# A change to a kernel

A Trainium2 kernel in raw Bass. Each change is traced through the code before it is run; then its result is given, and at the end why.

## The inputs

From the reference program:

~~~python
kernel_name = 'mk_flamingo_gated_d1_seqx_r4_f1eb8e'
~~~

The reference program's inputs, by name, type and shape:

~~~text
x: float32 [4, 1024, 256]
ctx_1024: float32 [4, 77, 256]
mask_Bx1xSxS2_if1: int32 [4, 1, 1024, 77]
g_xattn: float32 [1]
g_ffn: float32 [1]
L0_xattn_w_q: float32 [256, 256]
L0_xattn_b_q: float32 [256]
L0_xattn_w_k: float32 [256, 256]
L0_xattn_b_k: float32 [256]
L0_xattn_w_v: float32 [256, 256]
L0_xattn_b_v: float32 [256]
L0_xattn_w_o: float32 [256, 256]
L0_xattn_b_o: float32 [256]
L0_ffn_gate_w: float32 [4, 256]
L0_ffn_eg: float32 [4, 688, 256]
L0_ffn_eu: float32 [4, 688, 256]
L0_ffn_ed: float32 [4, 256, 688]
L0_ffn_sg: float32 [688, 256]
L0_ffn_su: float32 [688, 256]
L0_ffn_sd: float32 [256, 688]
~~~

## The kernel

This version passes the check below. Parts that the changes do not touch are left out, as marked.

~~~python
import concourse.bass as bass
from concourse import mybir
from contextlib import ExitStack
fp32 = mybir.dt.float32
f32r = mybir.dt.float32r
i32 = mybir.dt.int32
u8 = mybir.dt.uint8
ALU = mybir.AluOpType
ACT = mybir.ActivationFunctionType
AX = mybir.AxisListType
P = 128
B, S, H = 4, 1024, 256
SK = 77
NH, DH = 16, 16
N = B * S
NT = N // P
UT = 2
NU = NT // UT
UB = NU // B
KC = H // P
HH = NH // 2
HW = HH * SK
CH = 5
PW = CH * P
# ... lines 25 to 30 stand in the diff
FH = FF // 2
GU_CUTS = ((0, 512), (512, 1024), (1024, 2 * FF))
GUB = len(GU_CUTS)
FT = FF - (FC - 1) * P
LO_AT = P // 2
NS = (N * TOPK + E * (P - 1)) // P
PASSES = ((0, 0), (0, 1), (1, 0))
XR = 6
NE = N * TOPK // P
EG = 8
# ... lines 41 to 47 left out
def pair_chunk(pair):
    return pair * 2 * SK // P
def value_pieces():
    for m in range(KC):
        for hh in range(HH):
            k = 0
            while k < SK:
                row = hh * SK + k
                n = min(SK - k, P - row % P)
# ... lines 57 to 70 left out
def flamingo(nc, x, ctx_in, mask, g_x, g_f, w_q, b_q, w_k, b_k, w_v, b_v, w_o, b_o,
# ... lines 72 to 79 left out
    AT = [SB0, SB0 + E * GU1 + GAP]
# ... lines 81 to 88 left out
    ident = rest.sb("ident", [P, P])
# ... lines 90 to 94 left out
def load_matrix(eng, v, raw, s_raw, q):
    n, kind = q // 3, "gud"[q % 3]
    src = v["e" + kind][n]
    if kind == "d":
        eng.dma_start(raw[:, 0:KC * FF].rearrange("p (c i) -> p c i", i=FF),
                      src.rearrange("(c p) i -> p c i", p=P)).then_inc(s_raw, 16)
    else:
        full = (FC - 1) * P
        eng.dma_start(raw[:, 0:(FC - 1) * H].rearrange("p (c h) -> p c h", h=H),
                      src[0:full, :].rearrange("(c p) h -> p c h", p=P)).then_inc(s_raw, 16)
        eng.dma_start(raw[0:FF - full, (FC - 1) * H:FC * H], src[full:FF, :]).then_inc(s_raw, 16)
def routed(nc, v, sem, place, banks):
    ident, wgu, wd, expert_of, slots, slot_id = (v[k] for k in (
        "ident", "wgu", "wd", "expert_of", "slots", "slot_id"))
# ... lines 109 to 114 left out
    get_at, add_at = ([sb(f"{n}_at{k}", [P, 1], i32) for k in range(2)] for n in ("get", "add"))
# ... lines 116 to 149 left out
    def on_gpsimd(pool, s_rows_out):
        gather = gathers(pool)
        def add(j, k):
# ... lines 153 to 158 left out
            pool.indirect_dma_start(out, bass.IndirectOffsetOnAxis(add_at[k][:, :], 0),
                                    yout[k][:, :], None, compute_op=ALU.add).then_inc(s_add, 16)
        gather(2, 0)
        for j in range(2):
# ... lines 163 to 166 left out
            add(j, j)
        with pool.Fori(1, (NS - 3) // 2) as h:
            for k in range(2):
                gather(2 * h + k + 3, 1 - k)
                add(2 * h + k, k)
        for j in range((NS - 3) // 2 * 2, NS):
            if j + 3 < NS:
                gather(j + 3, 1 - j % 2)
            add(j, j % 2)
        pool.wait_ge(s_add, 16 * NS)
    def x_high(act):
        def x_hi(j):
            act.wait_ge(s_xT, j + 1)
            wait(act, s_gu, j)
            act.activation(fxT[0][:, :, :], p_x[:, 0:KC * P].rearrange("p (c t) -> p c t", t=P),
                           ACT.Copy).then_inc(s_xhi, 1)
        return x_hi
    def on_scalar(act, down_high):
        x_hi = x_high(act)
        def step(j, k):
# ... lines 187 to 198 left out
            act.activation(hT[0][:, 0:4, :], p_h[0][:, :].rearrange("p (c t) -> p c t", t=P), ACT.Copy)
            act.activation(hT[0][:, 4:FC, :], p_h[1][:, 0:2 * P].rearrange("p (c t) -> p c t", t=P),
                           ACT.Copy).then_inc(s_hhi, 1)
# ... lines 202 to 204 left out
    def x_low(dve):
        def x_lo(j):
            dve.wait_ge(s_xhi, j + 1)
            nc.vector.tensor_tensor(fxT[1][:, :, :], p_x[:, 0:KC * P].rearrange("p (c t) -> p c t", t=P),
                                    fxT[0][:, :, :], ALU.subtract).then_inc(s_xlo, 1)
# ... lines 210 to 212 left out
    def on_vector(dve, down_low):
        x_lo = x_low(dve)
        def result(j, k):
            dve.wait_ge(s_y, j + 1)
            wait(dve, s_add, 16 * (j - 1))
            nc.vector.tensor_scalar(yout[k][:, :], p_y[:, 0:H], slots[:, bass.ds(j, 1)], None,
                                    ALU.mult).then_inc(s_yo, 1)
        def step(j, k):
# ... lines 221 to 223 left out
            nc.vector.tensor_tensor(hid[:, 0:FF], p_gu[:, FF:2 * FF], sil[:, :], ALU.mult).then_inc(s_hid, 1)
            nc.vector.tensor_tensor(hid[:, (FC - 1) * P + LO_AT:(FC - 1) * P + LO_AT + FT],
                                    p_gu[:, 2 * FF - FT:2 * FF], sil[:, FF - FT:FF], ALU.mult).then_inc(s_dup, 1)
# ... lines 227 to 236 left out
            nc.vector.tensor_tensor(hT[1][:, 0:4, :], p_h[0][:, :].rearrange("p (c t) -> p c t", t=P),
                                    hT[0][:, 0:4, :], ALU.subtract)
            nc.vector.tensor_tensor(hT[1][:, 4, :], p_h[1][:, 0:P], hT[0][:, 4, :], ALU.subtract)
            nc.vector.tensor_tensor(hT[0][LO_AT:P, FC - 1, :], p_h[1][LO_AT:P, P:2 * P],
                                    hT[0][LO_AT:P, FC - 1, :], ALU.subtract).then_inc(s_hlo, 1)
# ... lines 242 to 245 left out
    def rows_T(pe):
        def x_T(j, k):
            pe.wait_ge(s_gat[k], 16 * (j // 2 + 1))
            wait(pe, s_xlo, j)
            for c in range(KC):
                last = nc.tensor.transpose(p_x[:, c * P:(c + 1) * P], xin[k][:, c * P:(c + 1) * P], ident[:, :])
            last.then_inc(s_xT, 1)
        return x_T
    def on_tensor(pe):
# ... lines 255 to 276 left out
        def hidden_T(j):
            pe.wait_ge(s_hid, j + 1)
            wait(pe, s_hlo, j)
            for c in range(FC):
                if c == FC - 1:
                    pe.wait_ge(s_dup, j + 1)
                last = nc.tensor.transpose(p_h[c // 4][:, (c % 4) * P:(c % 4 + 1) * P], hid[:, c * P:(c + 1) * P],
                                           ident[:, :])
# ... lines 285 to 314 left out
def attend_share_route(nc, v):
    ident, tgf, xf, out, AT, GU1, WD1, rest = (v[k] for k in ("ident", "tgf", "xf", "out", "AT", "GU1", "WD1", "rest"))
# ... lines 317 to 323 left out
    with st:
# ... lines 325 to 335 left out
        vblk = sb("vblk", [P, 2, KC * HH, 2 * DH])
# ... lines 337 to 345 left out
        kTs = [sb(f"kT_{s}", [P, KC, B * SK], f32r) for s in ("hi", "lo")]
        xnT = sb("xnT", [P, 2, KC, UT * P])
        sb = Home(nc, AT[3], AT[3] + 2 * WD1).sb
        vall = sb("vall", [SK, B, H])
        wq = sb("wq", [P, KC, H])
        wo = sb("wo", [P, KC, H])
        kT = sb("kT", [P, KC, B * SK])
        mask_in = sb("mask_in", [P, 2, UT, SK], i32)
# ... lines 354 to 367 left out
        ctx_sb = pro.sb("ctx_sb", [SK, B, H])
        pro = Home(nc, rest.at, rest.at + 6144)
        hT = [sb("shT_hi", [P, FC, UT * P], f32r)]
        ctxT = pro.sb("ctxT", [P, KC, B * SK])
        wk = pro.sb("wk", [P, KC, H])
# ... lines 373 to 375 left out
        bv = pro.sb("bv", [SK, H])
        gw_sb = pro.sb("gw_sb", [E, H])
# ... lines 378 to 386 left out
        gwT = sb("gwT", [P, KC, CG])
        bk = sb("bk", [P, KC])
# ... lines 389 to 392 left out
        blind = sb("blind", [P, 2, UT, SK], i32)
# ... lines 394 to 434 left out
        p_s = ps("p_s", [P, 4, 512])
        p_t = ps("p_t", [P, 512])
        p_m = ps("p_m", [P, 512])
        p_f = [ps(f"p_f{k}", [P, 512]) for k in range(2)]
        s_ctx, s_wk, s_wv, s_wq, s_wo, s_gw, s_bias, s_tgb, s_init = (sem(n) for n in (
            "s_ctx", "s_wk", "s_wv", "s_wq", "s_wo", "s_gw", "s_bias", "s_tgb", "s_init"))
# ... lines 441 to 447 left out
        (s_id, s_own, s_zero, s_vzero, s_wpad, s_tail, s_const, s_ctxps, s_ctxT, s_gwps, s_gwT, s_kps, s_kT,
         s_khi, s_klo, s_vps, s_vall, s_kbhi, s_kblo, s_kbnext, s_tg, s_tgh, s_bog, s_z) = (sem(n) for n in (
             "s_id s_own s_zero s_vzero s_wpad s_tail s_const s_ctxps s_ctxT s_gwps s_gwT s_kps s_kT "
             "s_khi s_klo s_vps s_vall s_kbhi s_kblo s_kbnext s_tg s_tgh s_bog s_z").split())
# ... lines 452 to 466 left out
        late = routed(nc, v, sem, {"ring": ring, "rows": (rows_at_home, rows_at_home + 16384)},
                      (p_s[:, 0:GUB, :].rearrange("p b n -> p (b n)"), p_m, p_f, p_t))
# ... lines 469 to 480 left out
        def cols(ap, n=UT):
            return ap.rearrange("p (c t) -> p c t", c=n)
        wide_f = [p_f[0], p_s[:, 2, :], p_s[:, 3, :], p_f[1]]
        def bank_at(use, n):
            return wide_f[use % 4] if n >= LATE else p_f[use % 2]
# ... lines 486 to 489 left out
        def e_bank(G):
            if G >= LAST3 + 2 * len(GU):
                return (p_t, p_s[:, 3, :])[(G - LAST3) % 2]
            if G >= LAST3:
                return (p_s[:, 0, :], p_s[:, 1, :], p_t, p_f[0], p_s[:, 2, :])[(G - LAST3) % 5]
            return p_s[:, G % 2, :]
# ... lines 496 to 500 left out
        def w_pieces(w, k, j, c0, cn, bank):
            whole = min(cn, FC - 1 - c0) * P
            if c0 + cn < FC:
                yield w[:, k, j * SGU + c0 * P:j * SGU + c0 * P + whole], bank[:, 0:whole]
            elif j == 0:
                yield w[:, k, c0 * P:FF], bank[:, 0:FF - c0 * P]
            else:
                yield w[:, k, SGU + c0 * P:SGU + c0 * P + whole], bank[:, 0:whole]
                yield w[:, k, LAST_UP:LAST_UP + FT], bank[:, whole:whole + FT]
# ... lines 510 to 521 left out
        def e_part(G, s):
            e, kind, k, c0, cn = e_group(G)
            bank = e_bank(G)
            if kind == "d":
                return (ewd[s][:, e * FC + c0:e * FC + c0 + cn, :],
                        bank[:, 0:cn * H].rearrange("p (c h) -> p c h", h=H))
            o = 0 if kind == "g" else FF
            w = min((c0 + cn) * P, FF) - c0 * P
            return ewgu[s][:, e * KC + k, o + c0 * P:o + c0 * P + w], bank[:, 0:w]
# ... lines 531 to 536 left out
        def _(sp):
            def load_x(n):
                if n >= XR:
                    sp.wait_ge(s_x1st[n % XR], 16 * (n // XR))
                    sp.wait_ge(s_xn, n - XR + 1)
                sp.dma_start(xr[:, n % XR, :, :], x_u[:, n, :, :]).then_inc(s_x[n % XR], 16)
# ... lines 543 to 545 left out
            def place_values(b, part, parts):
                sp.wait_ge(s_vall, 2)
                sp.wait_ge(s_vzero, 1)
                wait(sp, s_PV, UB * (b - 1))
                for m, hh, k0, k1, c, r0 in list(value_pieces())[part::parts]:
# ... lines 551 to 553 left out
                    sp.dma_start(vblk[r0:r0 + k1 - k0, b % 2, at, hh % 2 * DH:(hh % 2 + 1) * DH],
                                 vall[k0:k1, b, h * DH:(h + 1) * DH],
# ... lines 556 to 569 left out
            def load_x1(n):
                sp.wait_ge(s_x1st[n % XR], 16 * (n // XR + 1))
                wait(sp, s_y, n - 1)
                sp.dma_start(x1in[:, n % 2, :, :].rearrange("p t h -> p (t h)"), x1_d[n]).then_inc(s_x1in[n % 2], 16)
            def store_y(n):
                sp.wait_ge(s_y, n + 1)
                sp.dma_start(o_u[:, n, :, :], yout[:, n % 2, :, :]).then_inc(s_out[n % 2], 16)
            def expert_matrix(q):
                if q < 2:
                    sp.wait_ge(s_wtr, PER)
# ... lines 580 to 588 stand in the diff
            load_x(1)
            sp.dma_start(gw_sb[:, :], v["gate_w"]).then_inc(s_gw, 16)
            load_mask(1)
            full = (FC - 1) * P
            for k, kind in enumerate("gu"):
                src = v["s" + kind]
                sp.dma_start(raw[k][:, 0:(FC - 1) * H].rearrange("p (c h) -> p c h", h=H),
                             src[0:full, :].rearrange("(c p) h -> p c h", p=P)).then_inc(s_sraw[kind], 16)
                sp.dma_start(raw[k][0:FT, (FC - 1) * H:FC * H], src[full:FF, :]).then_inc(s_sraw[kind], 16)
            sp.dma_start(wo[:, :, :], v["w_o"].rearrange("(c p) d -> p c d", p=P)).then_inc(s_wo, 16)
            for n in range(2, 4):
                load_x(n)
# ... lines 601 to 604 left out
            def step(i):
                if i >= 1 and has(i + 3):
                    load_x(i + 3)
# ... lines 608 to 634 left out
                if i > 0 and (i - 1) // UB + 1 < B:
# ... lines 636 to 656 left out
        def _(pool):
            def rstd(n, k, s_mv, s_ve, s_pw, s_rs, s_used):
# ... lines 659 to 661 left out
                pool.tensor_tensor(rs[k][:, par, :], mv[k][:, par, :, 1], epst[:, :], ALU.add).then_inc(s_ve, 1)
                pool.tensor_tensor(nb[k][:, par, :], mv[k][:, par, :, 0], minus[:, :], ALU.mult).then_inc(s_ve, 1)
# ... lines 664 to 666 left out
                pool.tensor_tensor(nb[k][:, par, :], nb[k][:, par, :], rs[k][:, par, :], ALU.mult).then_inc(s_rs, 1)
# ... lines 668 to 671 left out
            def residual_bias(n):
# ... lines 673 to 676 left out
                pool.tensor_tensor(u, u, bog[:, :].unsqueeze(1).broadcast_to([P, UT, H]), ALU.add).then_inc(s_xb, 1)
            def normalise(n, j):
                t, m = j % 2, j // 2
                pool.wait_ge(s_rec, 4 * n + j + 1)
                pr_ = prob[n % 2][t][:, m * PW:m * PW + HW].rearrange("p (h k) -> p h k", k=SK)
                pool.tensor_tensor(pr_, pr_, rinv[:, t, m * HH:(m + 1) * HH].unsqueeze(2).broadcast_to([P, HH, SK]),
                                   ALU.mult).then_inc(s_P, 1)
            def key_block(b, s, m, done):
                return pool.tensor_tensor(
                    kblk[s][:, b % 2, m * HW:(m + 1) * HW].rearrange("p (h k) -> p h k", h=HH),
                    kTs[s][:, m, b * SK:(b + 1) * SK].unsqueeze(1).broadcast_to([P, HH, SK]),
                    own[:, :].unsqueeze(2).broadcast_to([P, HH, SK]), ALU.mult).then_inc(done, 1)
            def xn_lo(n):
# ... lines 690 to 692 left out
                pool.tensor_tensor(xns[1][:, n % 2, :, :], xin[:, n % 2, :, :], xns[0][:, n % 2, :, :],
                                   ALU.subtract).then_inc(s_xnlo, 1)
            def h_lo(n, c):
                pool.wait_ge(s_hhi, FC * n + c + 1)
                wait(pool, s_D, n)
                pool.tensor_tensor(hT[1][:, c, :], hid[:, c, :], hT[0][:, c, :], ALU.subtract).then_inc(s_hlo, 1)
            pool.memset(ident[:, :], 0.0).then_inc(s_id, 1)
            pool.memset(own[:, :], 1.0).then_inc(s_own, 1)
            pool.memset(half[:, :], -0.5).then_inc(s_const, 1)
            pool.memset(epst[:, :], EPS).then_inc(s_const, 1)
            pool.memset(minus[:, :], -1.0).then_inc(s_const, 1)
            pool.wait_ge(s_id, 1)
            pool.affine_select(out=ident[:, :], in_=ident[:, :], compare_op=ALU.not_equal, fill=1.0,
                               base=0, pattern=[[-1, P]], channel_multiplier=1).then_inc(s_id, 1)
            pool.wait_ge(s_own, 1)
            pool.affine_select(out=own[:, :], in_=own[:, :], compare_op=ALU.is_ge, fill=0.0,
                               base=0, pattern=[[-DH, HH]], channel_multiplier=1).then_inc(s_own, 1)
            pool.wait_ge(s_own, 2)
# ... lines 711 to 718 stand in the diff
                key_block(0, 1, m, s_kblo)
            rstd1(1)
            for s in range(2):
                pool.memset(swgu[s][:, :, FF:LAST_UP].bitcast(fp32), 0.0).then_inc(s_wpad, 1)
            pool.memset(gwT[:, :, :], 0.0).then_inc(s_gwT, 1)
            pool.memset(tail[:, :, :], 0.0).then_inc(s_wpad, 1)
            pool.memset(hT[0][:, FC - 1, :].bitcast(fp32), 0.0).then_inc(s_wpad, 1)
            residual_bias(0)
            pool.memset(zeros[:, :], 0.0).then_inc(s_z, 1)
            def down_tail():
                pool.wait_ge(s_wpad, 4)
                pool.wait_ge(s_sraw["d"], 16)
                src = raw[0][:, 0:KC * FF].rearrange("p (c i) -> p c i", i=FF)[:, :, FF - FT:FF]
                pool.tensor_copy(tail[:, :, 0:FT], src).then_inc(s_tail, 1)
                pool.tensor_copy(tail[:, :, LO_AT:LO_AT + FT], src).then_inc(s_tail, 1)
            def tails(e):
                q = 3 * e + 2
                pool.wait_ge(s_raw[q % 2], raw_count(q))
                if e == 0:
                    pool.wait_ge(s_wtr, PER)
                else:
                    pool.wait_ge(s_etr, PER * e)
                src = raw[q % 2][:, 0:KC * FF].rearrange("p (c i) -> p c i", i=FF)[:, :, FF - FT:FF]
                pool.tensor_copy(tail[:, :, 0:FT], src).then_inc(s_tail, 1)
                pool.tensor_copy(tail[:, :, LO_AT:LO_AT + FT], src).then_inc(s_tail, 1)
# ... lines 744 to 749 stand in the diff
                pool.wait_ge(s_xn, NU)
                for k in range(XR):
                    pool.wait_ge(s_x1st[k], 16 * len(range(k, NU, XR)))
                pool.memset(below[:, :], 1.0).then_inc(s_pool, 1)
                pool.memset(ones[:, :], 1.0).then_inc(s_consts, 1)
                for k in range(2):
                    pool.memset(fresh[k][:, :], 1.0).then_inc(s_pool, 1)
                pool.wait_ge(s_pool, 3)
                for k, n in enumerate((E, NT)):
                    pool.memset(fresh[k][:, :].rearrange("p (a b) -> p a b", b=n)[:, :, 0], 0.0).then_inc(s_consts, 1)
# ... lines 760 to 853 left out
            def row_ids(g):
# ... lines 855 to 859 left out
                pool.tensor_tensor(at_val[g % 2][:, :, 0, :], at_til[g % 2][:, :, :],
                                   id_cols[:, columns(g)].unsqueeze(2).broadcast_to(shape), ALU.mult).then_inc(s_vid, 1)
            def low_shares(g):
                shape = [P, EG, NSP]
                pool.tensor_tensor(at_val[g % 2][:, :, 2, :], at_til[g % 2][:, :, :],
                                   w_parts[1][:, columns(g)].unsqueeze(2).broadcast_to(shape),
                                   ALU.mult).then_inc(s_vlo, 1)
# ... lines 867 to 952 left out
        def _(act):
# ... lines 954 to 961 left out
            def xT_copy(n):
                act.wait_ge(s_xT, n + 1)
                wait(act, s_q, n)
                act.activation(xT[:, :, :], cols(p_m[:, :]), ACT.Copy).then_inc(s_xTc, 1)
# ... lines 966 to 972 left out
            def exps(n, j, h0=0, h1=HH):
# ... lines 974 to 978 left out
                for h in range(h0, h1):
                    hd = m * HH + h
                    col = (h % 4) * SK
                    last = act.activation(prob[n % 2][t][:, m * PW + h * SK:m * PW + (h + 1) * SK],
                                          p_s[:, 2 * t + h // 4, col:col + SK], ACT.Exp,
# ... lines 984 to 986 left out
            def t_copy(n, g):
                act.wait_ge(s_T, 5 * n + g + 1)
                wait(act, s_PV, n)
                act.activation(pT[:, 2 * g:2 * g + 2, :], cols(p_t[:, :]), ACT.Copy).then_inc(s_Tc, 1)
            def xn_copy(n):
# ... lines 992 to 994 left out
                act.activation(xnT[:, n % 2, :, :], cols(p_m[:, :]), ACT.Copy).then_inc(s_xnc, 1)
            def lg_copy(n):
                act.wait_ge(s_lg, n + 1)
                act.activation(lgT[:, n, :], p_t[:, 0:UT * P // 4], ACT.Copy).then_inc(s_lgc, 1)
            def xn_hi(n):
                act.wait_ge(s_xin[n % 2], 16 * (n // 2 + 1))
                wait(act, s_F, FC * (n - 1))
                act.activation(xns[0][:, n % 2, :, :], xin[:, n % 2, :, :], ACT.Copy).then_inc(s_xnhi, 1)
# ... lines 1003 to 1008 left out
            def h_hi(n, c):
# ... lines 1010 to 1014 left out
                act.activation(hT[0][0:r, c, :], hid[0:r, c, :], ACT.Copy).then_inc(s_hhi, 1)
            def w_hi(w):
                kind, k, c0, cn = w_group(w)
                act.wait_ge(s_wtr, w + 1)
                bank = p_f[w % 2]
                if kind == "d":
                    last = act.activation(swd[0][:, c0:c0 + cn, :], bank[:, :].rearrange("p (c h) -> p c h", h=H),
                                          ACT.Copy)
                else:
                    for dst, src in w_pieces(swgu[0], k, "gu".index(kind), c0, cn, bank):
                        last = act.activation(dst, src, ACT.Copy)
                last.then_inc(s_whi, 1)
            def e_hi(G):
# ... lines 1028 to 1038 left out
                    act.wait_ge(s_F, FC * NU)
                if G == LAST3 + 2 * len(GU):
                    act.wait_ge(s_D, NU)
                dst, src = e_part(G, 0)
                act.activation(dst, src, ACT.Copy).then_inc(s_ehi, 1)
            act.dma_start(bk[:, :], v["b_k"].rearrange("(c p) -> p c", p=P), allow_slow_non_contiguous=True).then_inc(s_bias, 16)
            act.dma_start(bq[:, :], v["b_q"].rearrange("(c p) -> p c", p=P), allow_slow_non_contiguous=True).then_inc(s_bias, 16)
            act.dma_start(bv[:, :], v["b_v"].partition_broadcast(SK)).then_inc(s_bias, 16)
            act.dma_start(tgx[:, :], v["g_x"].partition_broadcast(P), allow_slow_non_contiguous=True).then_inc(s_tgb, 16)
            act.dma_start(tgf[:, :], v["g_f"].partition_broadcast(P), allow_slow_non_contiguous=True).then_inc(s_tgb, 16)
# ... lines 1049 to 1064 stand in the diff
                exps(0, 1)
                xT_copy(1)
                w_hi(0)
                exps(0, 2)
                q_hi(1)
                exps(0, 3, 0, HH // 2)
                w_hi(1)
                w_hi(2)
                normed(2)
                exps(0, 3, HH // 2)
# ... lines 1075 to 1213 left out
            def shares_at(g):
# ... lines 1215 to 1219 left out
                for c in range(EG):
                    col = g * EG + c
                    last = act.activation(at_val[g % 2][:, c, 1, :], at_til[g % 2][:, c, :], ACT.Copy,
# ... lines 1223 to 1389 left out
        def _(dve):
            def settle():
                dve.sem_inc(s_turn, 1)
            def stats(n, src, k, s_bst, s_mv):
                for t in range(UT):
                    last = nc.vector.bn_stats(bst[k][:, t, :], src[:, t, :])
# ... lines 1396 to 1401 left out
            def stats_1(n):
                dve.wait_ge(s_x[n % XR], 16 * (n // XR + 1))
                wait(dve, s_rs1, n - 1)
                settle()
                stats(n, xr[:, n % XR, :, :], 0, s_bst1, s_mv1)
            def attended(n):
# ... lines 1408 to 1410 left out
                nc.vector.scalar_tensor_tensor(out=slot, in0=cols(p_m[:, :]), scalar=tgx[:, :], in1=slot,
                                               op0=ALU.mult, op1=ALU.add).then_inc(s_x1, 1)
            def attention_out(n):
                dve.wait_ge(s_PV, n + 1)
                wait(dve, s_Wo, n)
                nc.vector.tensor_copy(oT[:, :, :], cols(p_m[:, :])).then_inc(s_oT, 1)
            def last_t_copy(n):
# ... lines 1418 to 1420 left out
                nc.vector.tensor_copy(pT[:, 8:10, :], cols(p_t[:, :])).then_inc(s_Tc, 1)
            def normed_2(n):
# ... lines 1423 to 1426 left out
                for t in range(UT):
                    last = nc.vector.scalar_tensor_tensor(
                        out=xn[:, par, t, :], in0=xr[:, n % XR, t, :], scalar=rs[1][:, par, t:t + 1],
                        in1=nb[1][:, par, t:t + 1].broadcast_to([P, H]), op0=ALU.mult, op1=ALU.add)
# ... lines 1431 to 1437 left out
            def q_lo(n):
                dve.wait_ge(s_qhi, n + 1)
                for m in range(KC):
                    last = nc.vector.scalar_tensor_tensor(
                        out=qT[1][:, n % 2, m, :], in0=p_m[:, m * UT * P:(m + 1) * UT * P], scalar=bq[:, m:m + 1],
                        in1=qT[0][:, n % 2, m, :], op0=ALU.add, op1=ALU.subtract)
# ... lines 1444 to 1448 left out
            def half_max(n, j):
# ... lines 1450 to 1454 left out
                sc = p_s[:, 2 * t:2 * t + 2, 0:4 * SK].rearrange("p n (h k) -> p n h k", k=SK)
                shape = [P, 2, 4, SK]
# ... lines 1457 to 1467 left out
            def inner(n, c):
                bank = f_bank(n, c)
                if c < FC - 1:
                    r, up = P, bank[:, UT * P:2 * UT * P]
                else:
                    r, up = FT, bank[LO_AT:LO_AT + FT, 0:UT * P]
                dve.wait_ge(s_th, FC * n + c + 1)
                half_gate = th[0:r, (FC * n + c) % 4, :]
                nc.vector.scalar_tensor_tensor(out=half_gate, in0=half_gate, scalar=1.0, in1=bank[0:r, 0:UT * P],
                                               op0=ALU.add, op1=ALU.mult).then_inc(s_ah, 1)
# ... lines 1478 to 1480 left out
                nc.vector.tensor_tensor(hid[0:r, c, :], up, half_gate, ALU.mult).then_inc(s_hid, 1)
            def last_lo(n):
                dve.wait_ge(s_hhi, FC * (n + 1))
                nc.vector.tensor_tensor(hT[0][LO_AT:LO_AT + FT, FC - 1, :], hid[0:FT, FC - 1, :],
                                        hT[0][0:FT, FC - 1, :], ALU.subtract).then_inc(s_hlast, 1)
            def result(n):
# ... lines 1487 to 1491 left out
                nc.vector.scalar_tensor_tensor(out=yout[:, n % 2, :, :], in0=cols(d_bank(n)[:, :]),
                                               scalar=tgfh[:, :], in1=x1in[:, n % 2, :, :], op0=ALU.mult,
                                               op1=ALU.add).then_inc(s_y, 1)
            def w_lo(w):
                kind, k, c0, cn = w_group(w)
                dve.wait_ge(s_whi, w + 1)
                bank = p_f[w % 2]
                if kind == "d":
                    last = nc.vector.tensor_tensor(swd[1][:, c0:c0 + cn, :], bank[:, :].rearrange("p (c h) -> p c h", h=H),
                                                   swd[0][:, c0:c0 + cn, :], ALU.subtract)
                else:
                    j = "gu".index(kind)
                    for (dst, src), (hi, _) in zip(w_pieces(swgu[1], k, j, c0, cn, bank),
                                                   w_pieces(swgu[0], k, j, c0, cn, bank)):
                        last = nc.vector.tensor_tensor(dst, src, hi, ALU.subtract)
                last.then_inc(s_wlo, 1)
            def e_lo(G):
                dve.wait_ge(s_ehi, G + 1)
                dst, src = e_part(G, 1)
                nc.vector.tensor_tensor(dst, src, e_part(G, 0)[0], ALU.subtract).then_inc(s_elo, 1)
            def key_hi(m):
                nc.vector.tensor_tensor(
                    kblk[0][:, 0, m * HW:(m + 1) * HW].rearrange("p (h k) -> p h k", h=HH),
                    kTs[0][:, m, 0:SK].unsqueeze(1).broadcast_to([P, HH, SK]),
                    own[:, :].unsqueeze(2).broadcast_to([P, HH, SK]), ALU.mult).then_inc(s_kbhi, 1)
            nc.vector.memset(hidden[:, :], -10000.0).then_inc(s_zero, 1)
            for k in range(2):
                for t in range(UT):
# ... lines 1520 to 1542 stand in the diff
                nc.vector.tensor_tensor(vall[:, 2 * k:2 * k + 2, :], cols(p_f[k][0:SK, :]),
                                        bv[:, :].unsqueeze(1).broadcast_to([SK, 2, H]), ALU.add).then_inc(s_vall, 1)
            dve.wait_ge(s_tg, 2)
            nc.vector.tensor_scalar(bog[:, :], bog[:, :], tgx[:, :], None, ALU.mult).then_inc(s_bog, 1)
            nc.vector.tensor_scalar(tgfh[:, :], tgf[:, :], 0.5, None, ALU.mult).then_inc(s_tgh, 1)
            dve.wait_ge(s_tgh, 1)
# ... lines 1549 to 1554 stand in the diff
                half_max(0, 2)
                stats_1(2)
                w_lo(0)
                no_sight(1)
                half_max(0, 3)
                recip(0, 1)
                q_lo(1)
                recip(0, 2)
                w_lo(1)
                w_lo(2)
                half_max(1, 0)
                w_lo(3)
                stats_1(3)
# ... lines 1568 to 1588 left out
                stats_1(4)
# ... lines 1590 to 1603 left out
                stats_1(5)
# ... lines 1605 to 1616 left out
            def even_step(i):
# ... lines 1618 to 1624 left out
                if has(i + 2):
                    stats_1(i + 2)
# ... lines 1627 to 1653 left out
            def odd_step(i):
# ... lines 1655 to 1664 left out
                if has(i + 2):
                    stats_1(i + 2)
# ... lines 1667 to 1700 left out
            def first_of(dst, values, top):
                dve.wait_ge(s_consts, 4)
                link(tt(eq[:, :, :], values, top[:, :].unsqueeze(2).broadcast_to(wide), ALU.is_equal))
                link(nc.vector.tensor_tensor_scan(seen[:, :, :].rearrange("p t e -> p (t e)"), fresh[0][:, :],
                                                  eq[:, :, :].rearrange("p t e -> p (t e)"), 0.0, ALU.mult, ALU.add))
                link(nc.vector.scalar_tensor_tensor(out=dst[:, :, :], in0=seen[:, :, :], scalar=1.0, in1=eq[:, :, :],
                                                    op0=ALU.is_equal, op1=ALU.mult))
            def below_top():
# ... lines 1709 to 1712 left out
                lg = p_s[:, 0:2, :].rearrange("p b (t s) -> p (b t) s", s=CG)[:, :, 0:E]
                link(nc.vector.tensor_reduce(top1[:, :], lg, AX.X, ALU.max))
                tt(ex[:, :, :], lg, top1[:, :].unsqueeze(2).broadcast_to(wide), ALU.subtract).then_inc(s_p, 1)
            def probabilities():
                dve.wait_ge(s_ex, 1)
                link(nc.vector.tensor_reduce(den[:, :], pr[:, :, :], AX.X, ALU.add))
                link(nc.vector.reciprocal(den[:, :], den[:, :]))
                link(tt(pr[:, :, :], pr[:, :, :], den[:, :].unsqueeze(2).broadcast_to(wide), ALU.mult))
                link(nc.vector.tensor_reduce(top1[:, :], pr[:, :, :], AX.X, ALU.max))
            def without_first():
                link(nc.vector.scalar_tensor_tensor(out=left[:, :, :], in0=pick[0][:, :, :], scalar=-2.0,
                                                    in1=pr[:, :, :], op0=ALU.mult, op1=ALU.add))
                link(nc.vector.tensor_reduce(top2[:, :], left[:, :, :], AX.X, ALU.max))
            def chosen():
                link(tt(sel[:, :, :].rearrange("p e t -> p t e"), pick[0][:, :, :], pick[1][:, :, :], ALU.add))
            def ranks():
                link(nc.vector.tensor_tensor_scan(cum[:, :, :].rearrange("p e t -> p (e t)"), fresh[1][:, :],
                                                  sel[:, :, :].rearrange("p e t -> p (e t)"), 0.0, ALU.mult, ALU.add))
                nc.vector.tensor_copy(total[:, :], cum[:, :, NT - 1]).then_inc(s_tot, 1)
            def shares():
                link(nc.vector.scalar_tensor_tensor(out=den[:, :], in0=top1[:, :], scalar=1e-20, in1=top2[:, :],
                                                    op0=ALU.add, op1=ALU.add))
                link(nc.vector.reciprocal(den[:, :], den[:, :]))
            def weights():
                for k, top in enumerate((top1, top2)):
                    link(nc.vector.scalar_tensor_tensor(out=weight[:, k, :], in0=top[:, :], scalar=tgf[:, :],
                                                        in1=den[:, :], op0=ALU.mult, op1=ALU.mult))
                w_cols = weight[:, :, :].rearrange("p k t -> p (k t)")
                link(nc.vector.tensor_copy(w_parts[0][:, :], w_cols))
                link(tt(w_parts[1][:, :], w_cols, w_parts[0][:, :], ALU.subtract))
                dve.sem_inc(s_weights, 1)
            def counts():
                dve.wait_ge(s_base, 1)
                link(nc.vector.tensor_copy(base[:, :], p_t[:, 0:E]))
                link(ts(count[:, :], p_t[:, E:2 * E], float(P - 1), None, ALU.add))
# ... lines 1748 to 1751 left out
            def starts():
                nc.vector.memset(start[:, 0:1], 0.0).then_inc(s_zero, 1)
                dve.wait_ge(s_zero, 10)
                for e in range(1, E):
                    link(tt(start[:, e:e + 1], start[:, e - 1:e], padded[:, e - 1:e], ALU.add))
                link(nc.vector.scalar_tensor_tensor(out=base[:, :], in0=base[:, :], scalar=-1.0, in1=start[:, :],
                                                    op0=ALU.add, op1=ALU.add))
            def numbered():
                link(tt(cum[:, :, :], cum[:, :, :], base[:, :].unsqueeze(2).broadcast_to([P, E, NT]), ALU.add))
            def position(k):
                link(tt(ttmp[:, :, :], pick[k][:, :, :], cum[:, :, :].rearrange("p e t -> p t e"), ALU.mult))
                link(nc.vector.tensor_reduce(posf[:, k * NT:(k + 1) * NT], ttmp[:, :, :], AX.X, ALU.add))
# ... lines 1764 to 1769 left out
            def experts_of_tiles():
# ... lines 1771 to 1773 left out
                for e in range(2, E):
                    link(ts(hit[:, :], tile_at[:, :], start[0:1, e:e + 1], None, ALU.is_ge))
                    link(tt(te[:, :], te[:, :], hit[:, :], ALU.add))
# ... lines 1777 to 1792 left out
            def table():
                dve.wait_ge(s_spread, PIECES)
                ts(spare[:, :], p_m[:, 0:NS], 0.0, row_at[:, :], ALU.is_equal, ALU.mult).then_inc(s_table, 1)
                nc.vector.tensor_copy(slots[:, :], p_m[:, NSP:NSP + NS]).then_inc(s_table, 1)
                dve.wait_ge(s_table, 2)
                nc.vector.scalar_tensor_tensor(out=slot_id[:, :], in0=p_m[:, 0:NS], scalar=float(N), in1=spare[:, :],
                                               op0=ALU.add, op1=ALU.add).then_inc(s_table, 1)
                tt(slots[:, :], p_m[:, 2 * NSP:2 * NSP + NS], slots[:, :], ALU.add).then_inc(s_table, 1)
# ... lines 1801 to 1948 left out
        def _(pe):
            def x_T(n):
# ... lines 1951 to 1953 left out
                for k in range(KC):
                    for t in range(UT):
                        last = nc.tensor.transpose(p_m[:, (k * UT + t) * P:(k * UT + t + 1) * P],
                                                   xh[:, t, k * P:(k + 1) * P], ident[:, :])
# ... lines 1958 to 1965 left out
            def scores(n, j):
                t, m = j % 2, j // 2
                b = n // UB
                wait(pe, s_exp, 4 * n + j - 1)
                if j == 0:
                    pe.wait_ge(s_qlo, n + 1)
                if b == 0:
                    pe.wait_ge(s_kbhi, m + 1)
                    pe.wait_ge(s_kblo, m + 1)
                else:
                    pe.wait_ge(s_kbnext, 4 * b)
                for q, (x, w) in enumerate(PASSES):
                    for k in range(2):
                        c0 = m * HW + k * 4 * SK
                        rows = slice(k * P // 2, (k + 1) * P // 2)
                        last = nc.tensor.matmul(p_s[:, 2 * t + k, 0:4 * SK], qT[x][rows, n % 2, m, t * P:(t + 1) * P],
                                                kblk[w][rows, b % 2, c0:c0 + 4 * SK], start=(q == 0), stop=(q == 2))
                last.then_inc(s_S, 1)
            def prob_T(n, g):
                pe.wait_ge(s_P, 4 * n + (2 if g < 2 else 4))
                wait(pe, s_Tc, 5 * n + g)
                if n == 0 and g == 0:
                    pe.wait_ge(s_gwT, 2)
                if g == 0:
                    wait(pe, s_lgc, n - 1)
                for k in range(2):
                    for t in range(UT):
                        c = 2 * g + k
                        last = nc.tensor.transpose(p_t[:, (k * UT + t) * P:(k * UT + t + 1) * P],
                                                   prob[n % 2][t][:, c * P:(c + 1) * P], ident[:, :])
                last.then_inc(s_T, 1)
            def prob_v(n):
# ... lines 1998 to 2002 left out
                for m in range(KC):
                    for k in range(2):
                        for pair in range(HH // 2):
                            d0 = pair * 2 * DH
                            last = nc.tensor.matmul(p_m[d0:d0 + 2 * DH, m * UT * P:(m + 1) * UT * P],
                                                    vblk[:, b % 2, (m * (HH // 2) + pair) * 2 + k, :],
# ... lines 2009 to 2020 left out
            def xn_T(n):
# ... lines 2022 to 2024 left out
                for k in range(KC):
                    for t in range(UT):
                        last = nc.tensor.transpose(p_m[:, (k * UT + t) * P:(k * UT + t + 1) * P],
                                                   xn[:, n % 2, t, k * P:(k + 1) * P], ident[:, :])
                last.then_inc(s_xnT, 1)
            def logits(n):
# ... lines 2031 to 2033 left out
                for k in range(KC):
                    rows = xnT[:, n % 2, k, :].rearrange("p (t j) -> p j t", j=4)
                    for j in range(4):
                        last = nc.tensor.matmul(p_t[CG * j:CG * (j + 1), 0:UT * P // 4], gwT[:, k, :], rows[:, j, :],
                                                start=(k == 0), stop=(k == KC - 1), tile_position=(0, CG * j))
                last.then_inc(s_lg, 1)
            def logits_T():
                pe.wait_ge(s_lgc, NU)
                pe.wait_ge(s_exp, 4 * NU)
                for pair in range(NU // 2):
                    last = nc.tensor.transpose(p_s[:, pair // 4, pair % 4 * P:(pair % 4 + 1) * P],
                                               lgT[:, 2 * pair:2 * pair + 2, :].rearrange("p u t -> p (u t)"), ident[:, :])
                last.then_inc(s_lgT, 1)
            def gate_up(n, c, part=None):
# ... lines 2048 to 2050 left out
                bank = f_bank(n, c)
                for j in halves if part is None else (part,):
                    for k in range(KC):
                        for q, (w, x) in enumerate(PASSES):
                            last = nc.tensor.matmul(bank[:, j * UT * P:(j + 1) * UT * P],
# ... lines 2056 to 2082 left out
            def down(n, part=None):
# ... lines 2084 to 2092 left out
                bank = d_bank(n)
                for t in range(UT) if part is None else (part,):
                    at = slice(t * P, (t + 1) * P)
                    for c in range(FC - 1):
                        for q, (x, w) in enumerate(PASSES):
                            nc.tensor.matmul(bank[:, t * H:(t + 1) * H], hT[x][:, c, at], swd[w][:, c, :],
                                             start=(c == 0 and q == 0), stop=False)
                    for w in range(2):
                        last = nc.tensor.matmul(bank[:, t * H:(t + 1) * H], hT[0][:, FC - 1, at], swd[w][:, FC - 1, :],
# ... lines 2102 to 2104 left out
            def w_T(w):
# ... lines 2106 to 2110 left out
                bank = p_f[w % 2]
                src_raw = raw["gud".index(kind) % 2]
                pe.wait_ge(s_sraw[kind], 16 if kind == "d" else 32)
                if kind == "d":
                    if c0 + cn == FC:
                        pe.wait_ge(s_tail, 2)
                    for c in range(c0, c0 + cn):
                        for kk in range(KC):
                            src = tail[:, kk, :] if c == FC - 1 else src_raw[:, kk * FF + c * P:kk * FF + (c + 1) * P]
                            last = nc.tensor.transpose(bank[:, (c - c0) * H + kk * P:(c - c0) * H + (kk + 1) * P],
                                                       src, ident[:, :])
                else:
                    for c in range(c0, c0 + cn):
                        r = P if c < FC - 1 else FT
                        last = nc.tensor.transpose(bank[:, (c - c0) * P:(c - c0) * P + r],
                                                   src_raw[0:r, c * H + k * P:c * H + (k + 1) * P], ident[0:r, 0:r])
                last.then_inc(s_wtr, 1)
            def e_T(G):
# ... lines 2129 to 2144 left out
                bank = e_bank(G)
                pe.wait_ge(s_raw[q % 2], raw_count(q))
                for c in range(c0, c0 + cn):
                    r = min(P, FF - c * P)
                    if kind == "d":
                        if c == FC - 1:
                            pe.wait_ge(s_tail, 2 * e + 4)
                        for kk in range(KC):
                            src = tail[:, kk, :] if c == FC - 1 else raw[q % 2][:, kk * FF + c * P:kk * FF + (c + 1) * P]
                            last = nc.tensor.transpose(bank[:, (c - c0) * H + kk * P:(c - c0) * H + (kk + 1) * P],
                                                       src, ident[:, :])
                    else:
                        last = nc.tensor.transpose(bank[:, (c - c0) * P:(c - c0) * P + r],
                                                   raw[q % 2][0:r, c * H + k * P:c * H + (k + 1) * P], ident[0:r, 0:r])
                last.then_inc(s_etr, 1)
# ... lines 2160 to 2182 stand in the diff
                    pe.wait_ge(s_wv, 16)
                for b in range(2 * half, 2 * half + 2):
                    for k in range(KC):
                        last = nc.tensor.matmul(p_f[half][0:SK, b % 2 * H:(b % 2 + 1) * H],
                                                ctxT[:, k, b * SK:(b + 1) * SK], wv[:, k, :],
# ... lines 2188 to 2197 stand in the diff
                w_T(1)
                scores(0, 3)
                q_T(1)
                w_T(2)
                scores(1, 0)
                prob_T(0, 0)
                w_T(3)
                w_T(4)
                x_T(2)
                prob_T(0, 1)
                scores(1, 1)
# ... lines 2209 to 2211 left out
                scores(1, 2)
                prob_T(0, 3)
                prob_T(0, 4)
                scores(1, 3)
                prob_v(0)
                scores(2, 0)
# ... lines 2218 to 2220 left out
                scores(2, 1)
# ... lines 2222 to 2225 left out
                scores(2, 2)
# ... lines 2227 to 2230 left out
                scores(2, 3)
# ... lines 2232 to 2234 left out
                scores(3, 0)
                prob_T(2, 0)
                out_proj(1)
                scores(3, 1)
# ... lines 2239 to 2241 left out
                scores(3, 2)
# ... lines 2243 to 2248 left out
                scores(3, 3)
                logits(1)
                prob_v(2)
            def even_step(i):
                n = (i - FIRST) // 2
                if has(i):
                    scores(i, 0)
# ... lines 2256 to 2261 left out
                if has(i):
                    scores(i, 1)
# ... lines 2264 to 2270 left out
                if has(i):
                    scores(i, 2)
# ... lines 2273 to 2280 left out
                if has(i):
                    scores(i, 3)
# ... lines 2283 to 2290 left out
            def odd_step(i):
                n = (i - FIRST) // 2
                if has(i):
                    scores(i, 0)
                    scores(i, 1)
# ... lines 2296 to 2311 left out
                if has(i):
                    scores(i, 2)
                    scores(i, 3)
# ... lines 2315 to 2330 left out
            def bases():
# ... lines 2332 to 2334 left out
                nc.tensor.matmul(p_t[:, 0:E], below[:, :], total[:, :], start=True, stop=True)
                nc.tensor.matmul(p_t[:, E:2 * E], ones[:, :], total[:, :], start=True, stop=True).then_inc(s_base, 1)
# ... lines 2337 to 2478 left out
def kernel(**inputs):
# ... lines 2480 to 2492 left out
    return r.results[0]["out_rows"][0:N].reshape(B, S, H)
~~~

## The check

Each version is built for the chip and then run in the instruction-level simulator with its race detector on. The run must end, and the outputs must be finite and agree with the reference within bounds. A version can fail by a data race, a semaphore race, a deadlock, NaN or inf, wrong values, a read of memory that it has not written, or a refusal by the build. The simulator fills memory that was never written with NaN and refuses most reads of bytes that still belong to an earlier tile.

## Change 1, to the kernel above

~~~diff
--- before.py
+++ after.py
@@ -25,6 +25,7 @@
 E = 4
 EPS = 1e-5
 CG = 32
+GW_AT = 480
 TOPK = 2
 FF = 688
 FC = -(-FF // P)
@@ -580,9 +581,9 @@
                 else:
                     sp.wait_ge(s_etr, groups_before(q - 1))
                 load_matrix(sp, v, raw[q % 2], s_raw[q % 2], q)
+            load_x(0)
             sp.dma_start(ctx_sb[:, :, :], v["ctx_in"].rearrange("b k d -> k b d")).then_inc(s_ctx, 16)
             sp.dma_start(wk[:, :, :], v["w_k"].rearrange("(c p) d -> p c d", p=P)).then_inc(s_wk, 16)
-            load_x(0)
             sp.dma_start(wq[:, :, :], v["w_q"].rearrange("(c p) d -> p c d", p=P)).then_inc(s_wq, 16)
             load_mask(0)
             sp.dma_start(wv[:, :, :], v["w_v"].rearrange("(c p) d -> p c d", p=P)).then_inc(s_wv, 16)
@@ -711,8 +712,8 @@
             pool.affine_select(out=own[:, :], in_=own[:, :], compare_op=ALU.is_ge, fill=0.0,
                                base=DH - 1, pattern=[[DH, HH]], channel_multiplier=-1).then_inc(s_own, 1)
             pool.wait_ge(s_const, 3)
+            pool.memset(vblk[:, :, :, :], 0.0).then_inc(s_vzero, 1)
             rstd1(0)
-            pool.memset(vblk[:, :, :, :], 0.0).then_inc(s_vzero, 1)
             pool.wait_ge(s_own, 3)
             pool.wait_ge(s_klo, 1)
             for m in range(KC):
@@ -744,6 +745,9 @@
             def next_keys(i, m):
                 b = i // UB + 1
                 if i % UB in (1, 2) and b < B:
+                    if b == 1:
+                        pool.wait_ge(s_khi, 2)
+                        pool.wait_ge(s_klo, 2)
                     wait(pool, s_S, 4 * UB * (b - 1))
                     key_block(b, i % UB - 1, m, s_kbnext)
             def route_consts():
@@ -1049,16 +1053,15 @@
             act.dma_start(bog[:, :], v["b_o"].partition_broadcast(P)).then_inc(s_tgb, 16)
             normed(0)
             act.wait_ge(s_kT, 2)
-            act.activation(kTs[0][:, :, :], kT[:, :, :], ACT.Copy).then_inc(s_khi, 1)
+            act.activation(kTs[0][:, :, 0:SK], kT[:, :, 0:SK], ACT.Copy).then_inc(s_khi, 1)
             xT_copy(0)
             act.wait_ge(s_bias, 48)
             q_hi(0)
             act.wait_ge(s_tgb, 48)
             act.activation(tgx[:, :], tgx[:, :], ACT.Tanh).then_inc(s_tg, 1)
             act.activation(tgf[:, :], tgf[:, :], ACT.Tanh).then_inc(s_tg, 1)
-            act.wait_ge(s_gwps, 1)
-            act.wait_ge(s_gwT, 1)
-            act.activation(gwT[:, :, 0:E], p_t[:, 0:KC * E].rearrange("p (c e) -> p c e", e=E), ACT.Copy).then_inc(s_gwT, 1)
+            act.wait_ge(s_kT, 4)
+            act.activation(kTs[0][:, :, SK:B * SK], kT[:, :, SK:B * SK], ACT.Copy).then_inc(s_khi, 1)
             normed(1)
             def first_steps():
                 exps(0, 0)
@@ -1520,23 +1523,35 @@
                     for m in range(KC):
                         nc.vector.memset(prob[k][t][:, m * PW + HW:(m + 1) * PW], 0.0).then_inc(s_zero, 1)
             dve.wait_ge(s_zero, 9)
+            def keys_T(src, b0, b1):
+                for m in range(KC):
+                    nc.vector.tensor_scalar(kT[:, m, b0 * SK:b1 * SK], src[:, m * (b1 - b0) * SK:(m + 1) * (b1 - b0) * SK],
+                                            bk[:, m:m + 1], DH ** -0.5, ALU.add, ALU.mult).then_inc(s_kT, 1)
+            def keys_lo(b0, b1, n):
+                dve.wait_ge(s_khi, n + 1)
+                dve.wait_ge(s_kT, KC * (n + 1))
+                nc.vector.tensor_tensor(kTs[1][:, :, b0 * SK:b1 * SK], kT[:, :, b0 * SK:b1 * SK],
+                                        kTs[0][:, :, b0 * SK:b1 * SK], ALU.subtract).then_inc(s_klo, 1)
+            stats_1(0)
+            dve.wait_ge(s_ctxps, 1)
+            nc.vector.tensor_copy(ctxT[:, :, 0:SK], cols(p_s[:, 0, 0:KC * SK])).then_inc(s_ctxT, 1)
+            dve.wait_ge(s_bias, 48)
+            dve.wait_ge(s_kps, 1)
+            keys_T(p_s[:, 1, :], 0, 1)
+            dve.wait_ge(s_ctxps, 2)
             for k in range(KC):
-                dve.wait_ge(s_ctxps, k + 1)
-                nc.vector.tensor_copy(ctxT[:, k, :], p_s[:, k, 0:B * SK]).then_inc(s_ctxT, 1)
-            stats_1(0)
-            dve.wait_ge(s_bias, 48)
-            for m in range(KC):
-                dve.wait_ge(s_kps, m + 1)
-                nc.vector.tensor_scalar(kT[:, m, :], p_s[:, 2 + m, 0:B * SK], bk[:, m:m + 1], DH ** -0.5,
-                                        ALU.add, ALU.mult).then_inc(s_kT, 1)
-            dve.wait_ge(s_khi, 1)
-            dve.wait_ge(s_kT, 2)
-            nc.vector.tensor_tensor(kTs[1][:, :, :], kT[:, :, :], kTs[0][:, :, :], ALU.subtract).then_inc(s_klo, 1)
+                nc.vector.tensor_copy(ctxT[:, k, SK:B * SK], p_f[k][:, 0:(B - 1) * SK]).then_inc(s_ctxT, 1)
+            keys_lo(0, 1, 0)
             dve.wait_ge(s_own, 3)
             for m in range(KC):
                 key_hi(m)
             q_lo(0)
             no_sight(0)
+            dve.wait_ge(s_kps, 2)
+            dve.wait_ge(s_gwps, 1)
+            keys_T(p_t, 1, B)
+            dve.wait_ge(s_gwT, 1)
+            nc.vector.tensor_copy(gwT[:, :, 0:E], p_t[:, GW_AT:GW_AT + KC * E].rearrange("p (c e) -> p c e", e=E)).then_inc(s_gwT, 1)
             stats_1(1)
             def context_values(k):
                 dve.wait_ge(s_vps, k + 1)
@@ -1549,6 +1564,7 @@
             def first_steps():
                 half_max(0, 0)
                 half_max(0, 1)
+                keys_lo(1, B, 1)
                 context_values(0)
                 recip(0, 0)
                 context_values(1)
@@ -2160,23 +2176,32 @@
             pe.wait_ge(s_id, 2)
             pe.wait_ge(s_ctx, 16)
             for k in range(KC):
-                for b in range(B):
-                    last = nc.tensor.transpose(p_s[:, k, b * SK:(b + 1) * SK], ctx_sb[:, b, k * P:(k + 1) * P],
+                last = nc.tensor.transpose(p_s[:, 0, k * SK:(k + 1) * SK], ctx_sb[:, 0, k * P:(k + 1) * P], ident[0:SK, 0:SK])
+            last.then_inc(s_ctxps, 1)
+            def keys_of(b0, b1, bank):
+                for m in range(KC):
+                    for k in range(KC):
+                        last = nc.tensor.matmul(bank[:, m * (b1 - b0) * SK:(m + 1) * (b1 - b0) * SK],
+                                                wk[:, k, m * P:(m + 1) * P], ctxT[:, k, b0 * SK:b1 * SK],
+                                                start=(k == 0), stop=(k == KC - 1))
+                last.then_inc(s_kps, 1)
+            pe.wait_ge(s_ctxT, 1)
+            pe.wait_ge(s_wk, 16)
+            keys_of(0, 1, p_s[:, 1, :])
+            for k in range(KC):
+                for b in range(1, B):
+                    last = nc.tensor.transpose(p_f[k][:, (b - 1) * SK:b * SK], ctx_sb[:, b, k * P:(k + 1) * P],
                                                ident[0:SK, 0:SK])
-                last.then_inc(s_ctxps, 1)
-            pe.wait_ge(s_ctxT, KC)
-            pe.wait_ge(s_wk, 16)
-            for m in range(KC):
-                for k in range(KC):
-                    last = nc.tensor.matmul(p_s[:, 2 + m, 0:B * SK], wk[:, k, m * P:(m + 1) * P], ctxT[:, k, :],
-                                            start=(k == 0), stop=(k == KC - 1))
-                last.then_inc(s_kps, 1)
+            last.then_inc(s_ctxps, 1)
             x_T(0)
             pe.wait_ge(s_wq, 16)
             q_T(0)
+            pe.wait_ge(s_ctxT, 1 + KC)
+            keys_of(1, B, p_t)
             pe.wait_ge(s_gw, 16)
             for k in range(KC):
-                last = nc.tensor.transpose(p_t[:, k * E:(k + 1) * E], gw_sb[:, k * P:(k + 1) * P], ident[0:E, 0:E])
+                last = nc.tensor.transpose(p_t[:, GW_AT + k * E:GW_AT + (k + 1) * E], gw_sb[:, k * P:(k + 1) * P],
+                                           ident[0:E, 0:E])
             last.then_inc(s_gwps, 1)
             def values_of_context(half):
                 if half == 0:
@@ -2188,10 +2213,10 @@
                                                 start=(k == 0), stop=(k == KC - 1))
                 last.then_inc(s_vps, 1)
             def first_steps():
+                scores(0, 0)
+                scores(0, 1)
                 values_of_context(0)
-                scores(0, 0)
                 values_of_context(1)
-                scores(0, 1)
                 x_T(1)
                 scores(0, 2)
                 w_T(0)
~~~

### Trace

1. The hunks, in order.
 - Constants: adds `GW_AT = 480`, a column index into `p_t`.
 - Sync queue: `load_x(0)` is issued before the `ctx_sb` and `wk` loads (`s_x[0]`).
 - Pool: the `vblk` memset (`s_vzero`) moves ahead of `rstd1(0)`.
 - `next_keys`: for b == 1, waits `s_khi` 2 and `s_klo` 2.
 - Scalar: `kTs[0]` is made in two pieces (`s_khi` 1, 2). The `gwT` copy and its waits on `s_gwps` and `s_gwT` are removed, and a wait on `s_kT` 4 is added.
 - Vector start: `ctxT` and `kT` in two pieces (p_s banks 0 and 1, `p_f`, `p_t`), `keys_lo`, and the `gwT` copy now here with waits on `s_kps` 2, `s_gwps` 1 and `s_gwT` 1.
 - Vector `first_steps`: `keys_lo(1, B, 1)` added.
 - Tensor: batch 0 goes through p_s banks 0 and 1, batches 1 to 3 through `p_f[k]` and `p_t`; gate transposes move to columns 480 up.
 - Tensor `first_steps`: `scores(0, 0)` and `scores(0, 1)` go before `values_of_context`.

2. Shapes and banks. B = 4, SK = 77, KC = 2, E = 4. Batch 0 fills columns 0:154 of `p_s[:, 0, :]` and later of `p_s[:, 1, :]`. Batches 1 to 3 fill 231 columns of each `p_f[k]`. In `p_t` the keys fill 2·231 = 462 columns, the gate 480:488. All stay inside 512 fp32, one bank. Does the second `start=(k == 0)` in `p_t` spoil the first group? The Trainium skill says such a matmul clears the written-bits of the bank, not its data; group m = 0 has already ended when m = 1 starts. The numbers survive.

3. `s_ctxps`, `s_ctxT`, `s_kps`. Tensor increments `s_ctxps` to 1 after batch 0; vector copies bank 0 into `ctxT[:, :, 0:SK]`, giving `s_ctxT` 1; tensor waits `s_ctxT` 1 and writes bank 1, giving `s_kps` 1. Tensor then transposes batches 1 to 3, `s_ctxps` 2; vector makes two copies, `s_ctxT` 3; tensor waits `1 + KC` = 3. The counts agree. `values_of_context` overwrites `p_f` only after that wait, so the vector reads of `p_f` are over by then.

4. `s_kT`, `s_khi`, `s_klo`. `keys_T` increments `s_kT` once per m: 2 after batch 0, 4 after the rest. Scalar waits 2, then 4. `keys_lo(0, 1, 0)` waits `s_khi` 1 and `s_kT` 2; `keys_lo(1, B, 1)` waits 2 and 4. Pool's first `key_block(0, 1, m, s_kblo)` needs only batch 0 and has `s_klo` 1. `next_keys` for b == 1 reads batch 1, and the two new waits cover both pieces; batches 2 and 3 come later on the same queue.

5. `p_t` reuse. Vector waits `s_kps` 2 and `s_gwps` 1 before reading `p_t`, so no tensor write is open. `prob_T(0, 0)` waits `pe.wait_ge(s_gwT, 2)`; the second increment is now the vector `gwT` copy, issued behind `keys_T(p_t, 1, B)` on a strict FIFO queue. That access is covered if the queue reaches it.

6. Does every engine reach those lines? Vector runs `stats_1(0)`, the batch-0 copies, `keys_lo(0, 1, 0)`, `key_hi`, `q_lo(0)` and `no_sight(0)`. It then runs, in this order: `dve.wait_ge(s_kps, 2)`, `dve.wait_ge(s_gwps, 1)`, `keys_T(p_t, 1, B)`, `dve.wait_ge(s_gwT, 1)`, the `gwT` copy, `stats_1(1)`.
 Tensor supplies `s_kps` 2 and `s_gwps` 1 after `q_T(0)`, and waits for `s_ctxT` 3 from vector for them, which comes earlier in the vector stream. Those two waits can be met.

7. Who supplies `s_gwT` 1? The removed scalar copy incremented it only after waiting for 1, so the first increment was and is Pool's `pool.memset(gwT[:, :, :], 0.0).then_inc(s_gwT, 1)`. The other increment printed is the vector copy behind the wait itself. Pool's order is: `vblk` memset, `rstd1(0)`, waits `s_own` 3 and `s_klo` 1, two `key_block` calls, `rstd1(1)`, two `swgu` memsets, then the `gwT` memset. The diff moves only the `vblk` memset in that stretch, so `rstd1(1)` still stands in front of the `gwT` memset.

8. What does `rstd1(1)` need? `rstd(n, k, s_mv, ...)` takes the statistics semaphore as an argument and reads `mv[k][:, par, :, 1]` and `mv[k][:, par, :, 0]`. The statistics of unit 1 come from `stats_1(1)`, which passes `s_mv1` to `stats`. The lines that hold the wait (659 to 661, 668 to 671) are left out. The passing version must order that read of `mv` behind `stats_1(1)`, and `s_mv` is the parameter named for it.
 The cycle is therefore: vector stands at `dve.wait_ge(s_gwT, 1)` with `stats_1(1)` behind it; Pool stands in `rstd1(1)` for those statistics with the `gwT` memset behind it. Neither can move.

9. Was this loop present before? Formerly scalar waited for `s_gwT` 1, ahead of `normed(1)`, and vector went from `no_sight(0)` straight to `stats_1(1)`. Pool got its statistics, ran the memset and released scalar. Moving the copy to vector put the wait in front of the statistics. No other printed increment of `s_gwT` breaks the cycle, and it does not depend on timing.

10. Remaining places. Scalar gets `s_kT` 4, since `keys_T(p_t, 1, B)` comes before the blocked wait; it then runs to `normed(1)`, which needs `rstd1(1)` and stops too. Tensor's `scores(0, 0)` has its keys and `q_lo(0)`; `values_of_context` can also run, but `x_T(1)` needs normalised unit 1. `load_x(0)` ahead of the other loads only changes the issue order; each load has its own semaphore. The moved `vblk` memset has no new reader ahead of it. The vector `gwT` copy reads one PSUM tensor, which is legal.

11. Weighing. PSUM columns, banks and the split counts hold. The one fault is the cross wait between vector (`s_gwT` 1 before `stats_1(1)`) and Pool (`rstd1(1)` before the `gwT` memset), met on every schedule in the prologue, before any output. An unseen piece is the text of the wait in `rstd`; without it the `mv` read would already have raced. The forecast is a deadlock.

Verdict before the run: it deadlocks (chance of passing: 3 in 100).

### Result

The version deadlocked.

~~~text
DeadlockException: Deadlock detected!
simulate(): machine quiescent with 15 timeline(s) still parked — deadlock:
  Core 0: PL waits for DVE, DVE waits for PL.
  The program has branches, so an instruction said to be still to come may never run.
  Core 0: PL is stuck at I-689 (TensorTensor, kernel.py:663): ms_mv1 (Sem165) is 1 and must be >= 2. DVE I-3752 (BNStatsAggregate, kernel.py:1403) would add 1, but comes 6 instructions after I-3744
~~~

## Trying a fix

Steps 6 to 9 found this cycle. Pool (PL) at I-689 is rstd1(1), with ms_mv1 at 1 and needing 2; DVE's I-3752 belongs to stats_1(1), 6 instructions behind I-3744, the blocked s_gwT wait. Moving that wait and its copy behind stats_1(1) keeps both key pieces first.

~~~diff
--- before.py
+++ after.py
@@ -1551,7 +1551,7 @@
             dve.wait_ge(s_gwps, 1)
             keys_T(p_t, 1, B)
+            stats_1(1)
             dve.wait_ge(s_gwT, 1)
             nc.vector.tensor_copy(gwT[:, :, 0:E], p_t[:, GW_AT:GW_AT + KC * E].rearrange("p (c e) -> p c e", e=E)).then_inc(s_gwT, 1)
-            stats_1(1)
             def context_values(k):
                 dve.wait_ge(s_vps, k + 1)
~~~

stats_1(1) needs only x and rstd1(0), so Pool passes rstd1(1) and reaches the gwT memset, which releases vector. No count changes, and prob_T(0, 0) still waits s_gwT 2 before reusing p_t. Pool's later memsets stay behind both key pieces through stats_1(1). The remaining risk is a fault hidden by the deadlock: the longer life of kT, or an overlap with a buffer whose placement is left out. Chance of passing: 82 in 100.

The patched version passed the check.

The pass confirms that with `stats_1(1)` ahead of the `s_gwT` wait the cycle is gone, in the simulator; the patched version was not run on a chip. The patch cures the fault and keeps the change's split, giving up only the `gwT` copy's place before `stats_1(1)`. The try's "needs only x and rstd1(0)" is wrong about `rstd1(0)`: for n = 1 the printed `wait(dve, s_rs1, n - 1)` has count 0. Part of the body of `stats` (lines 1396 to 1401) is left out, so that `stats_1(1)` needs nothing else rests in part on lines not shown. The message does not name the semaphore at I-3744; that it is the `s_gwT` wait is read from the printed order.

## Why change 1 failed

In-order streams that each wait for a later increment of the other never advance; the rule comes from the code and the message. Before the change the `s_gwT` wait stood on the scalar queue, so `stats_1(1)` was never behind it.

On a chip the same waits would be unsatisfiable, which the Trainium skill's page on debugging hangs lists as a usual cause of a hang (not run).

The trace in hindsight. Steps 6 to 9 decided it, and they hold: the vector order, the only other `s_gwT` increment, and Pool's order. Step 8 inferred the statistics wait inside `rstd` from its `s_mv` parameter, since those lines are left out; the message confirms it. Step 10's remarks that `normed(1)` and `x_T(1)` stop too rest on left-out bodies, and the message names only Pool and vector. The patched version's pass bears out, for the simulator only, the bank, column and count checks of steps 2 to 5.

To carry over. When a copy and its wait move to another engine's queue, find who makes the awaited increment and what that engine must wait for first; if that comes later on the receiving queue, the two lock.
